# A change to a kernel

A Trainium2 kernel in raw Bass. Each change is traced through the code before it is run; then its result is given, and at the end why.

## The inputs

From the reference program:

~~~python
kernel_name = 'mk_gnn_preln_d2_gnn_r8_b9e438'
~~~

The reference program's inputs, by name, type and shape:

~~~text
x: float32 [6250, 128]
src: int32 [200000]
dst: int32 [200000]
edge_attr_64: float32 [200000, 64]
L0_gnn_W: float32 [128, 128]
L0_gnn_att: float32 [1, 4, 64]
L0_gnn_bias: float32 [128]
L1_gnn_W1: float32 [320, 256]
L1_gnn_b1: float32 [256]
L1_gnn_W2: float32 [256, 128]
L1_gnn_b2: float32 [128]
~~~

## The kernel

This version passes the check below. Parts that the changes do not touch are left out, as marked.

~~~python
from contextlib import ExitStack
import concourse.bass as bass
from concourse import mybir
F32 = mybir.dt.float32
BF16 = mybir.dt.bfloat16
I32 = mybir.dt.int32
F16 = mybir.dt.float16
ALU = mybir.AluOpType
ACT = mybir.ActivationFunctionType
X = mybir.AxisListType.X
P = 128
NODES, EDGES = 6250, 200000
D, HEADS, OC, ED, HID = 128, 4, 32, 64, 256
NB = -(-NODES // P)
NODES_P = NB * P
# ... lines 16 to 19 left out
BLK = P // 2
NBK = NODES_P // BLK
# ... lines 22 to 27 left out
F_SD, F_LOW, F_DLOW, F_DHIGH, F_IDX, REC = ED, ED + 4, ED + 5, ED + 6, ED + 7, ED + 8
FILL = 26
HF = HEADS + 1
HALF_ROW = 32
HG = G // 2
LK = HF * NB
# ... lines 34 to 54 left out
def freed(eng, sem, k, per=1):
    if not first(k, 2):
        eng.wait_ge(sem, (k - 1) * per)
class Chain:
    def __init__(self, eng, sem):
        self.eng, self.sem, self.n = eng, sem, 0
    def __call__(self, ins):
        self.n += 1
        ins.then_inc(self.sem, 1)
        self.eng.wait_ge(self.sem, self.n)
def row(ap, *dims):
    return ap.unsqueeze(1).to_broadcast(list(dims))
def col(ap, *dims):
    return ap.unsqueeze(len(dims) - 1).to_broadcast(list(dims))
def build(nc, x, src, dst, src_t, dst_t, ea, W, att, bias, W1, b1, W2, b2, out):
    dram = lambda name, shape, dt: nc.dram_tensor(name, shape, dt).ap()
# ... lines 71 to 75 left out
    h_d = dram("h_d", (NODES_P, D), F32)
    x2_d = dram("x2_d", (NODES_P, D), F32)
    q_d = dram("q_d", (NODES_P, HID), F32)
    src_v, dst_v = (a.rearrange("(p g j) -> p g j", p=P, j=G) for a in (src, dst))
    ea_v = ea.rearrange("(g p j) f -> g p j f", p=P, j=G)
    with ExitStack() as top:
        def sb(name, shape, dt, ctx=top):
            return ctx.enter_context(nc.sbuf_tensor(name, shape, dt))
        def pb(name, ctx, dt=F32):
            return ctx.enter_context(nc.psum_tensor(name, [P, 2048 // (4 if dt == F32 else 2)], dt))
        def sem(name):
            return top.enter_context(nc.semaphore(name))
# ... lines 88 to 105 left out
        with ExitStack() as edges:
# ... lines 107 to 118 left out
            with ExitStack() as ctx:
                FOUR = 4
                xs = sb("xs", [P, NB, D], F32, ctx)
                cent = sb("cent", [P, NB, D], F32, ctx)
                st = sb("st", [P, 4, NB], F32, ctx)
                hb = sb("hb", [P, D], F32, ctx)
                hT = sb("hT", [P, P], F32, ctx)
                hrow = sb("hrow", [P, D], F32, ctx)
                wx = sb("wx", [P, D + 2 * HEADS], F32, ctx)
# ... lines 128 to 145 left out
                s_in, s_int, s_iota = sem("inputs"), sem("ints_loaded"), sem("iota_ready")
# ... lines 147 to 157 left out
                def _(sp):
                    sp.dma_start(src_i[:, :, :], src_v).then_inc(s_int, 16)
                    sp.dma_start(xs[:, :, :], x.rearrange("(b p) d -> p b d", p=P)).then_inc(s_in, 16)
# ... lines 161 to 215 left out
                def _(v):
                    link = Chain(v, s_c)
# ... lines 218 to 223 left out
                    v.tensor_scalar(upper[:, :], part[:, 0:1], float(BLK), None, ALU.is_ge)
                    v.tensor_scalar(upper_col[:, :], iota[:, :], float(BLK), None, ALU.is_ge)
                    v.tensor_scalar(ident_b[:, :], iota[:, :], part[:, 0:1], None, ALU.is_equal)
                    v.tensor_scalar(not_below[:, :, :], row(iota[:, :], P, HG, P), part[:, 0:1], -3.0, ALU.is_ge, ALU.mult)
# ... lines 228 to 236 left out
                    v.tensor_scalar(in_half[:, :], upper[:, :], -float(BLK), part[:, 0:1], ALU.mult, ALU.add)
# ... lines 238 to 242 left out
                    v.tensor_scalar(mask[:, NB:LK].rearrange("p (h a) -> p h a", h=HEADS), row(pick[:, :], P, HEADS, NB),
# ... lines 244 to 258 left out
                    for s in range(2):
                        v.tensor_tensor(wa[:, s, :, :], wx[:, 0:D].rearrange("p (h c) -> p h c", h=HEADS),
                                        attb[:, :, s, :], ALU.mult)
                    link(v.memset(head[:, :, :], 0.0))
                    v.tensor_reduce(wx[:, D:D + 2 * HEADS], wa[:, :, :, :].rearrange("p s h c -> p (s h) c"),
                                    X, ALU.add).then_inc(s_wx, 1)
                    v.wait_ge(s_in, 16)
                    link(v.tensor_reduce(st[:, 0, :], xs[:, :, :], X, ALU.add))
                    link(v.tensor_scalar(st[:, 1, :], st[:, 0, :], 1.0 / D, None, ALU.mult))
                    v.tensor_tensor(cent[:, :, :], xs[:, :, :], col(st[:, 1, :], P, NB, D), ALU.subtract).then_inc(s_cent, 1)
# ... lines 269 to 278 left out
                    v.tensor_scalar(st[:, 3, :], st[:, 2, :], 1.0 / D, EPS, ALU.mult, ALU.add).then_inc(s_var, 1)
                    def onehot(g, par):
                        freed(v, s_hist, g)
                        tile = lambda a: a[:, bass.ds(g, 1), :].rearrange("p o j -> p (o j)")
                        v.tensor_tensor(oh_low[:, par, :, :], row(tile(low_src), P, P, G), iota_g[:, :, :], ALU.is_equal)
                        v.tensor_tensor(oh_high[:, par, :, :], col(tile(high_src), P, G, NB), row(iota_b[:, 0:NB], P, G, NB),
# ... lines 285 to 293 left out
                def _(pe):
                    def count(g, par, begin):
# ... lines 296 to 298 left out
                        for j in range(G):
                            mm = pe.matmul(hist[par][:, j * NB:G * NB], oh_low[:, par, :, j],
                                           row(oh_high[:, par, j, :], P, G - j, NB), start=(j == 0), stop=(j == G - 1),
                                           skip_group_check=True)
                        mm.then_inc(s_hist, 1)
                    def step(it):
# ... lines 305 to 307 left out
                        pe.transpose(tp[:, 0:P], hb[:, :], ident[:, :]).then_inc(s_t, 1)
# ... lines 309 to 313 left out
                        pe.matmul(mp[:, 0:D + 2 * HEADS], hT[:, :], wx[:, :], start=True, stop=True).then_inc(s_mm, 1)
# ... lines 315 to 321 left out
                def _(act):
                    act.dma_start(flat_i[:, 0, :], src_t.rearrange("(p c) -> p c", p=P)).then_inc(s_flat, 16)
                    act.dma_start(wx[:, 0:D], W).then_inc(s_attl, 16)
# ... lines 325 to 328 left out
                    def digit_rows(k):
                        act.wait_ge(s_fb, k + 1)
                        for r in range(3):
                            ins = act.activation(rows[:, 3 * k + r, :], bits[:, 2 + r, :], ACT.Copy)
                        ins.then_inc(s_row, 1)
                    meta_of = lambda f: meta[:, :, :, f].rearrange("p g j -> p (g j)")
                    act.wait_ge(s_sb, 1)
                    act.activation(meta_of(0), bits[:, 0, :], ACT.Copy)
# ... lines 337 to 340 left out
                    act.activation(meta_of(1), bits[:, 5, :], ACT.Copy)
                    act.activation(meta_of(2), bits[:, 6, :], ACT.Copy)
# ... lines 343 to 346 left out
                    def moved(it, k):
# ... lines 348 to 352 left out
                        act.activation(pre[:, k, :], hist[k % 2][:, 0:G * NB], ACT.Copy).then_inc(s_pre, 1)
                    def normed(it):
                        act.activation(hb[:, :], cent[:, bass.ds(it, 1), :].rearrange("p o d -> p (o d)"), ACT.Relu,
                                       scale=st[:, 1, bass.ds(it, 1)]).then_inc(s_h, 1)
                    def step(it, last=False):
# ... lines 358 to 361 left out
                        act.activation(hT[:, :], tp[:, 0:P], ACT.Copy).then_inc(s_hT, 1)
# ... lines 363 to 369 left out
                        act.activation(hrow[:, :], mp[:, 0:D], ACT.Copy)
                        act.activation(head[:, bass.ds(it, 1), 0:HEADS].rearrange("p o h -> p (o h)"), mp[:, D:D + HEADS], ACT.Copy)
                        act.activation(tab_sd[:, :, bass.ds(it, 1)].rearrange("p h o -> p (h o)"),
                                       mp[:, D + HEADS:D + 2 * HEADS], ACT.Copy).then_inc(s_ev, 1)
# ... lines 374 to 379 left out
            with ExitStack() as ctx:
                NBANK, DEEP = G // 2, 4
# ... lines 382 to 426 left out
                def _(act):
# ... lines 428 to 434 left out
                    def group(g, at, last=False):
                        if not first(g, DEEP):
                            act.wait_ge(s_sc[at], (g - at) * (4 * G))
                        act.dma_start(rec[:, at, :, 0:ED], ea_v[bass.ds(g, 1), :, :, :].rearrange("o p j f -> (o p) j f")
# ... lines 439 to 470 left out
                def _(v):
                    link = Chain(v, s_b)
# ... lines 473 to 497 left out
                    def table(g, par):
                        if not first(g):
                            v.wait_ge(s_tab, g)
                        v.tensor_tensor(tab[:, par, :, :], pre[:, par, :].rearrange("p (j a) -> p j a", j=G),
                                        row(tab[:, 1 - par, G - 1, :], P, G, NB), ALU.add).then_inc(s_tab, 1)
# ... lines 503 to 546 left out
                def _(pe):
                    def matched(g, par, k):
# ... lines 549 to 552 left out
                        for j in range(HG):
                            of = hx[0:R_DST, par, (k * HG + j) * P:(k * HG + j + 1) * P]
                            mm = pe.matmul(rk[k][:, j * P:(j + 1) * P], of, of, start=False, stop=True, skip_group_check=True)
                        mm.then_inc(s_rk, 1)
                    def looked(g, par, b):
                        if not first(g):
                            pe.wait_ge(s_red, (g - 1) * NBANK + (b + 1))
                        for k in range(2):
                            j = 2 * b + k
                            slots = slice(j * P, (j + 1) * P)
# ... lines 563 to 566 left out
                            mm = pe.matmul(to[:, NB:LK], low[:, par, 1, slots], tab_sd[:, :, :].rearrange("p h a -> p (h a)"),
                                           start=False, stop=True, skip_group_check=True)
                        mm.then_inc(s_lk, 1)
# ... lines 570 to 585 left out
        S = TILES
        pw = sb("pw", [P, NBK, HID], F32)
        agg = sb("agg", [P, NB, HID], F32)
        pw_flat = pw[:, :, :].rearrange("p b f -> p (b f)")
# ... lines 590 to 594 left out
        with ExitStack() as soft:
            with ExitStack() as ctx:
                CH = 4
# ... lines 598 to 614 left out
                s_in = [sem(f"fields_loaded{k}") for k in range(CH)]
# ... lines 616 to 624 left out
                def _(sp):
                    for k in range(CH):
                        sp.dma_start(fld[:, k * SC:(k + 1) * SC, :], recs[:, k * SC:(k + 1) * SC, F_SD:F_IDX]).then_inc(s_in[k], 16)
# ... lines 628 to 637 left out
                def _(pe):
                    def turned(k, both):
                        pe.wait_ge(s_endr, k + 1)
                        mm = pe.transpose(tps[0][0:HEADS, 0:P], ends[:, 0, :], ident[:, :])
                        if both:
                            mm = pe.transpose(tps[1][0:HEADS, 0:P], ends[:, 1, :], ident[:, :])
                        mm.then_inc(s_endt, 1)
                    def back(k, both):
                        pe.wait_ge(s_carr, k + 1)
                        mm = pe.transpose(tps[2][:, 0:HEADS], carT[:, 0, 0:P], ident[0:HEADS, 0:HEADS])
                        if both:
                            mm = pe.transpose(tps[2][:, HEADS:2 * HEADS], carT[:, 1, 1:P + 1], ident[0:HEADS, 0:HEADS])
                        mm.then_inc(s_cart, 1)
                    pe.wait_ge(s_ge, 1)
                    for k in range(4):
                        mm = pe.matmul(bp[k][0:HALF_ROW + 1, 0:part4], ones[0:NBK, 0:HALF_ROW + 1],
                                       rest[0:NBK, k * part4:(k + 1) * part4], start=True, stop=True)
                    mm.then_inc(s_bp, 1)
# ... lines 656 to 660 left out
                def _(act):
                    act.wait_ge(s_heads, 16 * NB)
                    act.dma_start(hd[:, :, :], head_d[0:SLOTS, :].rearrange("(p c) f -> p c f", p=P)).then_inc(s_hd, 16)
                    for k in range(CH):
                        act.wait_ge(s_in[k], 16)
                        at = slice(k * SC, (k + 1) * SC)
                        act.activation(low_dst[:, at], fld[:, at, DLOW], ACT.Copy)
                        act.activation(high_dst[:, at], fld[:, at, DHIGH], ACT.Copy).then_inc(s_ld, 1)
# ... lines 669 to 680 left out
                def _(v):
                    link = Chain(v, s_ch)
# ... lines 683 to 689 left out
                    for k in range(4):
                        ins = v.tensor_scalar(blk[:, k * part4:(k + 1) * part4], bp[k][0:HALF_ROW + 1, 0:part4], float(NBK - 1),
                                              None, ALU.min)
                    link(ins)
# ... lines 694 to 701 left out
                    for h in range(HEADS):
                        ins = v.tensor_tensor_scan(al[:, h, :], fwd[:, 0:S], hd[:, :, h], 0.0, ALU.mult, ALU.add)
                    link(ins)
# ... lines 705 to 712 left out
                    def exchange(k, op, both):
                        v.wait_ge(s_endt, k + 2)
                        for s in range(1 + both):
                            ins = v.tensor_copy(endsT[:, s, :], tps[s][0:HEADS, 0:P])
                        link(ins)
                        ins = v.tensor_tensor_scan(carT[:, 0, 1:P + 1], flagT[:, 0, 0:P], endsT[:, 0, :], 0.0, ALU.mult, op)
                        if both:
                            link(v.tensor_tensor_scan(carT[:, 1, 0:P][:, ::-1], flagT[:, 2, 0:P][:, ::-1], endsT[:, 1, ::-1], 0.0,
                                                      ALU.mult, op))
                            ins = v.tensor_tensor(carT[:, 1, 0:P], carT[:, 1, 0:P], flagT[:, 1, 0:P], ALU.mult)
                        ins.then_inc(s_carr, 1)
                    def carried(k, outs, op, both):
                        v.wait_ge(s_cart, k + 1)
                        link(v.tensor_copy(car[:, 0:1 + both, :].rearrange("p s h -> p (s h)"), tps[2][:, 0:(1 + both) * HEADS]))
                        for o, h in zip(outs, range(HEADS)):
                            ins = v.scalar_tensor_tensor(out=o, in0=from_first[:, :], scalar=car[:, 0, h:h + 1], in1=o,
                                                         op0=ALU.mult, op1=op)
                        link(ins)
# ... lines 731 to 742 left out
                    for k in range(CH):
                        v.wait_ge(s_in[k], 16)
                        at = slice(k * SC, (k + 1) * SC)
                        for h in range(HEADS):
                            ins = v.tensor_tensor(al[:, h, at], al[:, h, at], fld[:, at, h], ALU.add)
                        link(ins)
                        link(v.scalar_tensor_tensor(out=al[:, :, at], in0=al[:, :, at], scalar=SLOPE, in1=al[:, :, at],
                                                    op0=ALU.mult, op1=ALU.max))
                        for h in range(HEADS):
                            ins = v.tensor_tensor_scan(hd[:, at, h], no_head[:, at], al[:, h, at],
                                                       hd[:, k * SC - 1:k * SC, h] if k else 0.0, ALU.mult, ALU.max)
                        link(ins)
                    def spread():
                        for h in range(HEADS):
                            ins = v.tensor_tensor_scan(sc[:, h, ::-1], next_no_head[:, ::-1], hd[:, ::-1, h], 0.0, ALU.mult, ALU.max)
                        link(ins)
# ... lines 759 to 763 left out
                    link(v.tensor_scalar(low_out[:, :], low_in[:, :], BLK - 1, None, ALU.bitwise_and))
                    carried(1, [sc[:, h, :] for h in range(HEADS)], ALU.max, True)
                    for h in range(HEADS):
                        link(later(h, sc[:, h, :], ALU.max))
                        v.tensor_tensor(al[:, h, :], al[:, h, :], sc[:, h, :], ALU.subtract).then_inc(s_mr, 1)
                    v.tensor_copy(lowrow[:, :], low_out[:, :]).then_inc(s_lr, 1)
                    for h in range(HEADS):
                        v.wait_ge(s_exp, h + 1)
                        link(v.tensor_tensor(sc[:, h, :], sc[:, h, :], rest[:, :], ALU.mult))
                        link(v.tensor_tensor(sc[:, h, :], sc[:, h, :], al[:, h, :], ALU.add))
                        ins = v.tensor_tensor_scan(hd[:, :, h], no_head, sc[:, h, :], 0.0, ALU.mult, ALU.add)
                    link(ins)
                    spread()
                    exchange(2, ALU.add, True)
                    carried(2, [sc[:, h, :] for h in range(HEADS)], ALU.add, True)
                    for h in range(HEADS):
                        later(h, sc[:, h, :], ALU.add).then_inc(s_dn, 1)
                    v.wait_ge(s_ld, CH)
                    for h in range(HEADS):
                        v.wait_ge(s_r0, h + 1)
                        v.wait_ge(s_dn, h + 1)
                        link(v.tensor_tensor(line[HEADS], sc[:, h, :], line[h], ALU.mult))
                        link(v.scalar_tensor_tensor(out=sc[:, h, :], in0=line[HEADS], scalar=2.0, in1=line[h],
# ... lines 787 to 792 stand in the diff
            ENDS = [sum(SIZES[:c + 1]) for c in range(len(SIZES))]
            NC = len(SIZES)
            starts = [e - n for n, e in zip(SIZES, ENDS)]
            chunk = [slice(b, e) for b, e in zip(starts, ENDS)]
            ea_in = sb("g_ea", [P, 2, G, ED], F32, ctx)
            aux = sb("g_aux", [P, 2, G, REC - F_LOW], F32, ctx)
            lrow = sb("g_lrow", [P, 2, GE], BF16, ctx)
            mix = sb("g_mix", [P, 2, G, P], F32, ctx)
            oh = sb("g_oh", [P, 2, G, P], F32, ctx)
            qg = sb("g_q", [P, 2, G, HID], F32, ctx)
            hid = sb("g_hid", [P, PG, 2, HID], F32, ctx)
            minus = sb("g_minus", [P, 2, G], F32, ctx)
            one_col = sb("g_one", [P, 1], F32, ctx)
            tp = [pb(f"g_tp{k}", ctx) for k in range(2)]
            hp = [pb(f"g_hp{k}", ctx) for k in range(4)]
            ap = [pb(f"g_ap{k}", ctx) for k in range(2)]
            s_ld, s_lr, s_ix = ([sem(f"g_{n}_loaded{k}") for k in range(2)] for n in ("attributes", "rows", "index"))
            acc, qp, pp = ap[0], hp[0:2], hp[2:4]
            carve = lambda flat, at, n: flat[:, at:at + n]
            oh_w = carve(pw_flat, HEADS * S, 4 * G * HEADS * NB).rearrange("p (k j h a) -> p k j h a", k=4, j=G, h=HEADS)
            oh_low = carve(pw_flat, (2 * HEADS + 2) * S, 4 * GE).rearrange("p (k j q) -> p k j q", k=4, j=G)
            oh_high = carve(pw_flat, (2 * HEADS + 2) * S + 4 * GE, 4 * G * NB).rearrange("p (k j a) -> p k j a", k=4, j=G)
            x2 = carve(agg_flat, 0, NB * D).rearrange("p (b d) -> p b d", d=D)
            hh = carve(agg_flat, NB * D, NB * D).rearrange("p (b d) -> p b d", d=D)
# ... lines 817 to 826 stand in the diff
            d_dist, d_lo = sem("e_distances_ready"), sem("e_low_ready")
            s_x, s_hh, s_par, s_xb0 = sem("x_loaded"), sem("h_loaded"), sem("l1_weights_loaded"), sem("x_biased")
            s_pw, s_wg, s_nc = sem("w1c_loaded"), sem("sums_moved"), sem("l1_norm_chain")
# ... lines 830 to 836 stand in the diff
            s_tp, s_eaT, s_hp, s_pre = sem("g_turned"), sem("g_eaT_ready"), sem("g_product"), sem("g_pre_ready")
            s_hid, s_ap, s_agg = sem("g_hidden_ready"), sem("g_pair_summed"), sem("g_added")
            s_const, s_dist, s_neg = sem("g_constants"), sem("g_distances_ready"), sem("g_minus_ready")
            s_go2, s_tb, s_lb = sem("gather_begun"), sem("g_turn_begun"), sem("g_load_begun")
            block = ctx.enter_context(nc.Block())
            @block.sync
            def _(sp):
                def load(g, par):
                    one = bass.ds(g, 1)
                    recs = rec_d.rearrange("(g j p) f -> g p j f", p=P, j=G)[one, :, :, :].rearrange("o p j f -> (o p) j f")
                    if not first(g, 2):
                        sp.wait_ge(s_tp, g - 1)
                    sp.dma_start(ea_in[:, par, :, :], recs[:, :, 0:ED]).then_inc(s_ld[par], 16)
                    if not first(g, 2):
                        sp.wait_ge(s_dist, (g - 1) * 2)
                    sp.dma_start(lrow[ED:P, par, :], low_row_d.rearrange("(g e) -> g e", e=GE)[one, :]
                                 .to_broadcast([BLK, GE])).then_inc(s_lr[par], 16)
                    if not first(g, 2):
                        for u in range(PG):
                            sp.wait_ge(s_q[par][u], (g - par) * 16)
                        sp.sem_inc(s_lb, 1)
                        sp.wait_ge(s_oh, (g - 1) * 2)
                    sp.dma_start(aux[:, par, :, :], recs[:, :, F_LOW:REC]).then_inc(s_ix[par], 16)
                sp.dma_start(x2[:, :, :], x.rearrange("(b p) d -> p b d", p=P)).then_inc(s_x, 16)
                sp.dma_start(bias_b[:, :], bias.rearrange("(o f) -> o f", o=1).to_broadcast([P, D])).then_inc(s_par, 16)
                sp.dma_start(hh[:, :, :], h_d.rearrange("(b p) d -> p b d", p=P)).then_inc(s_hh, 16)
# ... lines 863 to 873 stand in the diff
            @block.gpsimd
# ... lines 875 to 884 stand in the diff
                    pool.sem_inc(s_go2, 1)
                    for j in range(G):
                        if j % 2 == 0 and not first(g, 2):
                            pool.wait_ge(s_hid, (g - 2) * PG + (j // 2 + 1))
                            pool.sem_inc(s_go2, 1)
                        pool.indirect_dma_start(qg[:, par, j, :], None, q_d,
                                                bass.IndirectOffsetOnAxis(ap=aux[:, par, j, F_IDX - F_LOW:REC - F_LOW].bitcast(I32), axis=0)
                                                ).then_inc(s_q[par][j // 2], 16)
                pairs(pool, gather, NGS)
            @block.vector
            def _(v):
                def weigh(g, at):
                    tile = lambda a: a[:, bass.ds(g * G, G)]
                    if not first(g, 4):
                        v.wait_ge(d_acc, g - 3)
                    v.tensor_tensor(oh_high[:, at, :, :], col(tile(high_dst), P, G, NB), row(iota[:, 0:NB], P, G, NB),
                                    ALU.is_equal).then_inc(d_hi, 1)
                    v.tensor_tensor(oh_low[:, at, 0:HG, :], col(low_dst[:, bass.ds(g * G, HG)], P, HG, P),
                                    row(iota[:, :], P, HG, P), ALU.is_equal)
                    v.wait_ge(d_hi, g + 1)
                    v.tensor_tensor(oh_w[:, at, :, :, :], oh_high[:, at, :, :].unsqueeze(2).to_broadcast([P, G, HEADS, NB]),
# ... lines 906 to 917 stand in the diff
                        by_head = hh[:, bs, :].rearrange("p b (h c) -> p b h c", h=HEADS)
# ... lines 919 to 924 stand in the diff
                        link(v.tensor_scalar(st[:, 1, bs], st[:, 0, bs], 1.0 / D, None, ALU.mult))
                    elif step == 3:
                        v.tensor_tensor(hh[:, bs, :], x2[:, bs, :], col(st[:, 1, bs], P, n, D), ALU.subtract).then_inc(s_cent, 1)
                    elif step == 4:
                        v.wait_ge(s_sq, c + 1)
                        link(v.tensor_reduce(st[:, 2, bs], sq[:, 0:n, :], X, ALU.add))
                        v.tensor_scalar(st[:, 3, bs], st[:, 2, bs], 1.0 / D, EPS, ALU.mult, ALU.add).then_inc(s_var, 1)
                    else:
                        v.wait_ge(s_std, c + 1)
                        v.reciprocal(st[:, 1, bs], st[:, 0, bs]).then_inc(s_rstd, 1)
                for step in range(6):
                    normalise(0, step)
                for c in range(NC):
                    for i in range(SIZES[c]):
                        b = chunk[c].start + i
                        v.scalar_tensor_tensor(out=x2[:, b, :], in0=b2_b[:, :], scalar=deg[:, b:b + 1], in1=x2[:, b, :],
                                               op0=ALU.mult, op1=ALU.add).then_inc(s_xb, 1)
                        for step in range(6):
# ... lines 943 to 950 stand in the diff
                    ins.then_inc(s_oh, 1)
                def add(g, par, u):
                    v.wait_ge(s_q[par][u], (g - par) * 16 + 32)
                    v.wait_ge(s_hp, g * PG + (u + 1))
                    v.tensor_tensor(qg[:, par, 2 * u:2 * u + 2, :], hp[u][:, :].rearrange("p (k f) -> p k f", k=2),
                                    qg[:, par, 2 * u:2 * u + 2, :], ALU.add).then_inc(s_pre, 1)
                def node_block(g, j):
                    return v.value_load(blk[HALF_ROW:HALF_ROW + 1, bass.ds(g * G + j, 1)], min_val=0, max_val=NB - 1)
                def collect(g, j, b):
                    v.wait_ge(s_ap, g * PG + (j // 2 + 1))
                    if not (first(g) and j == 0):
                        v.wait_ge(s_agg, g * G + j)
                    to = agg[:, bass.ds(b, 1), :].rearrange("p o f -> p (o f)")
                    v.tensor_tensor(to, to, ap[j // 2 % 2][:, j % 2 * HID:(j % 2 + 1) * HID], ALU.add).then_inc(s_agg, 1)
                def group(g, par, last=False):
                    for u in range(PG):
                        add(g, par, u)
                        sums = [(g, j) if j >= 0 else (g - 1, G + j) for j in (2 * u - 5, 2 * u - 4) if j >= 0 or not first(g)]
                        bs = [node_block(*at) for at in sums]
                        if len(sums) == 2:
                            collect(*sums[0], bs[0])
                        if not last and u >= 2:
# ... lines 973 to 975 left out
                        if sums:
                            collect(*sums[-1], bs[-1])
# ... lines 978 to 982 left out
                v.wait_ge(s_xs, 16 * NC)
# ... lines 984 to 995 left out
            def _(act):
                def turned_low(g, at):
                    if not first(g, 4):
                        act.wait_ge(d_acc, g - 3)
                    for j in range(HG, G):
                        ins = act.activation(oh_low[:, at, j, :], iota[:, :], ACT.Abs, bias=low_dst[:, bass.ds(g * G + j, 1)], scale=-1.0)
                    ins.then_inc(d_dist, 1)
# ... lines 1003 to 1006 left out
                act.wait_ge(d_acc, NGS)
                act.dma_start(pw[0:ED, :, :], W1[2 * D:2 * D + ED, :].unsqueeze(1).to_broadcast([ED, NBK, HID])).then_inc(s_pw, 16)
                def square(c):
                    act.wait_ge(s_cent, c + 1)
                    if c:
                        act.wait_ge(s_var, c)
                    act.activation(sq[:, 0:SIZES[c], :], hh[:, chunk[c], :], ACT.Square).then_inc(s_sq, 1)
                def root(c):
                    act.wait_ge(s_var, c + 1)
                    act.activation(st[:, 0, chunk[c]], st[:, 3, chunk[c]], ACT.Sqrt).then_inc(s_std, 1)
                def normed(b):
                    if b in starts:
                        act.wait_ge(s_rstd, starts.index(b) + 1)
                    if b >= 2:
                        act.wait_ge(s_t, b - 1)
                    act.activation(hb[:, b % 2, :], hh[:, b, :], ACT.Relu, scale=st[:, 1, b:b + 1]).then_inc(s_h, 1)
                square(0)
                root(0)
                normed(0)
                normed(1)
                for c in range(NC):
                    for i in range(SIZES[c]):
                        b = chunk[c].start + i
                        act.wait_ge(s_t, b + 1)
                        if b >= 2:
                            act.wait_ge(s_p, b - 1)
                        act.activation(hT[:, b % 2, :], tp[b % 2][:, 0:P], ACT.Copy).then_inc(s_hT, 1)
                        if c + 1 < NC and 3 * (SIZES[c] - 3) // 5 + 1 == i:
                            square(c + 1)
                        if c + 1 < NC and 4 * (SIZES[c] - 3) // 5 + 1 == i:
                            root(c + 1)
# ... lines 1038 to 1046 stand in the diff
                                          x2[:, chunk[c - 1], :]).then_inc(s_xs, 16)
                act.wait_ge(s_xb, NB)
                act.dma_start(x2_d[chunk[NC - 1].start * P:NB * P, :].rearrange("(b p) d -> p b d", p=P),
                              x2[:, chunk[NC - 1], :]).then_inc(s_xs, 16)
                def turned(g, par, k):
                    act.wait_ge(s_tp, g + 1)
                    if k == 0 and not first(g, 2):
                        act.wait_ge(s_hp, (g - 1) * PG)
                    act.activation(mix[0:ED, par, k:G:2, :], tp[par][k * ED:(k + 1) * ED, :].rearrange("p (j e) -> p j e", j=PG),
                                   ACT.Copy).then_inc(s_eaT, 1)
                def distance(g, par, half):
                    if half == 0:
                        act.wait_ge(s_lr[par], (g - par) * 8 + 16)
                    cols = slice(half * HG * P, (half + 1) * HG * P)
                    act.activation(mix[ED:P, par, half * HG:(half + 1) * HG, :].rearrange("p j q -> p (j q)"),
                                   lrow[ED:P, par, cols], ACT.Abs, bias=minus[ED:P, 0, 0:1]).then_inc(s_dist, 1)
                def turned_onehot(g, par, half):
                    act.wait_ge(s_dist, g * 2 + (half + 1))
                    at = mix[ED:P, par, half * HG:(half + 1) * HG, :].rearrange("p j q -> p (j q)")
                    act.activation(at, at, ACT.Relu, bias=one_col[ED:P, 0:1], scale=-1.0).then_inc(s_ohT, 1)
                def group(g, par, last=False):
                    for u in range(PG):
# ... lines 1069 to 1085 left out
                act.wait_ge(s_xs, 16 * NC)
                act.activation(agg[:, NB // 2:NB, :].rearrange("p b (s d) -> p (b s) d", d=P),
                               row(ones[:, :], P, 2 * (NB - NB // 2), P), ACT.Copy, scale=0.0).then_inc(s_az, 1)
# ... lines 1089 to 1093 left out
                group(NGS - 2, 0)
                group(NGS - 1, 1, last=True)
            @block.tensor
            def _(pe):
                def weighted(g, at):
                    pe.wait_ge(d_w, g + 1)
                    for j in range(G):
                        if j == HG:
                            pe.wait_ge(d_lo, g + 1)
                        mm = pe.matmul(acc[:, 0:HEADS * NB], oh_low[:, at, j, :],
                                       oh_w[:, at, j, :, :].rearrange("p h a -> p (h a)"),
                                       start=first(g) and j == 0, stop=isinstance(g, int) and g == NGS - 1 and j == G - 1,
                                       skip_group_check=True)
                    mm.then_inc(d_acc, 1)
                quads(pe, weighted, NGS)
                pe.wait_ge(s_par, 64)
                def turn_block(b):
                    if b >= 2:
                        pe.wait_ge(s_hT, b - 1)
                    pe.wait_ge(s_h, b + 1)
                    pe.transpose(tp[b % 2][:, 0:P], hb[:, b % 2, :], ident[:, :]).then_inc(s_t, 1)
                turn_block(0)
                for b in range(NB):
                    if b + 1 < NB:
                        turn_block(b + 1)
                    if b >= 2:
                        pe.wait_ge(s_qm, b - 1)
                    pe.wait_ge(s_hT, b + 1)
# ... lines 1122 to 1131 stand in the diff
                        pe.wait_ge(s_eaT, g * 2 - 2)
                    pe.sem_inc(s_tb, 1)
                    for u in range(PG):
                        mm = pe.transpose(tp[par][:, u * P:(u + 1) * P], ea_in[:, par, 2 * u:2 * u + 2, :].rearrange("p j f -> p (j f)"),
                                          ident[:, :])
                    mm.then_inc(s_tp, 1)
                def blocks_of(g, u):
                    return [pe.value_load(blk[0:1, bass.ds(g * G + 2 * u + k, 1)], min_val=0, max_val=NBK - 1) for k in range(2)]
                def hidden(g, par, u, b):
                    if u % 2 == 0:
                        pe.wait_ge(s_ohT, g * 2 + (u // 2 + 1))
                        if u == 0:
                            pe.wait_ge(s_eaT, g * 2 + 2)
                    if not first(g):
                        pe.wait_ge(s_pre, (g - 1) * PG + (u + 1))
                    for k in range(2):
                        mm = pe.matmul(hp[u][:, k * HID:(k + 1) * HID], mix[:, par, 2 * u + k, :],
                                       pw[:, bass.ds(b[k], 1), :].rearrange("p o f -> p (o f)"), start=True, stop=True)
                    mm.then_inc(s_hp, 1)
                def summed(g, par, u, begin=False):
                    if u % 2 == 0:
                        pe.wait_ge(s_oh, g * 2 + (u // 2 + 1))
# ... lines 1154 to 1156 left out
                    for k in range(2):
                        mm = pe.matmul(ap[u % 2][:, k * HID:(k + 1) * HID], oh[:, par, 2 * u + k, :], hid[:, u, k, :],
                                       start=True, stop=True)
                    mm.then_inc(s_ap, 1)
                def group(g, par, last=False):
                    for u in range(PG):
                        if u == PG - 1:
                            summed(g, par, 0, begin=first(g))
                        elif not first(g):
                            summed(g - 1, 1 - par, u + 1, begin=first(g - 1))
                        hidden(g, par, u, blocks_of(g, u))
                        if u == 0 and not last:
                            turn(g + 1, 1 - par)
                turn(0, 0)
                pe.wait_ge(s_wg, 1)
                pe.wait_ge(s_qm, NB)
                pe.wait_ge(s_pm, NB)
                pe.wait_ge(s_pw, 16)
                group(0, 0)
                group(1, 1)
                with pe.Fori(1, NGS // 2 - 1) as i:
                    group(i * 2, 0)
                    group(i * 2 + 1, 1)
                group(NGS - 2, 0)
                group(NGS - 1, 1, last=True)
                for u in range(1, PG):
                    summed(NGS - 1, 1, u)
# ... lines 1184 to 1211 stand in the diff
            def _(act):
                for b in range(NB):
                    act.wait_ge(s_t, b + 1)
                    if b >= DEEP:
                        act.wait_ge(s_op, b - DEEP + 1)
                    act.activation(aT[:, b % DEEP, :, :].rearrange("p s n -> p (s n)"), tp[b % DEEP][:, 0:2 * P], ACT.Copy
                                   ).then_inc(s_aT, 1)
            @block.tensor
            def _(pe):
                def turn(b):
                    if b >= DEEP:
                        pe.wait_ge(s_aT, b - DEEP + 1)
                    pe.sem_inc(s_tb, 1)
                    for s in range(2):
# ... lines 1226 to 1232 stand in the diff
                    if b >= 4:
                        pe.wait_ge(s_x, b - 3)
                    pe.wait_ge(s_aT, b + 1)
                    for s in range(2):
                        mm = pe.matmul(op[b % 4][:, 0:D], aT[:, b % DEEP, s, :], w2[:, s, :], start=(s == 0), stop=(s == 1))
                    mm.then_inc(s_op, 1)
def kernel(x, src, dst, edge_attr_64, L0_gnn_W, L0_gnn_att, L0_gnn_bias, L1_gnn_W1, L1_gnn_b1, L1_gnn_W2, L1_gnn_b2):
    import numpy as np
    import concourse.bacc as bacc
    from concourse.bass_utils import run_bass_kernel_spmd
    def padded(a, n, fill):
        a = np.asarray(a)
        return np.concatenate([a, np.full((n - a.shape[0],) + a.shape[1:], fill, a.dtype)])
    def turned(a):
        return a.reshape(NG, P, G).transpose(0, 2, 1).reshape(-1)
    def by_partition(a):
        return a.reshape(NG, P, G).transpose(1, 0, 2).reshape(-1)
    src_p, dst_p = padded(src, EDGES_P, NODES_P), padded(dst, EDGES_P, NODES_P)
    arrays = {
        "x": padded(x, NODES_P, 0), "src": by_partition(src_p), "dst": by_partition(dst_p), "src_t": turned(src_p), "dst_t": turned(dst_p),
        "ea": padded(edge_attr_64, EDGES_P, 0), "W": L0_gnn_W, "att": L0_gnn_att, "bias": L0_gnn_bias,
        "W1": L1_gnn_W1, "b1": L1_gnn_b1, "W2": L1_gnn_W2, "b2": L1_gnn_b2,
# ... lines 1255 to 1258 left out
    out = nc.dram_tensor("out", (NODES, D), F32, kind="ExternalOutput").ap()
# ... lines 1260 to 1262 left out
~~~

## The check

Each version is built for the chip and then run in the instruction-level simulator with its race detector on. The run must end, and the outputs must be finite and agree with the reference within bounds. A version can fail by a data race, a semaphore race, a deadlock, NaN or inf, wrong values, a read of memory that it has not written, or a refusal by the build. The simulator fills memory that was never written with NaN and refuses most reads of bytes that still belong to an earlier tile.

## Change 1, to the kernel above

~~~diff
--- before.py
+++ after.py
@@ -787,6 +787,8 @@
                                                     op0=ALU.subtract, op1=ALU.mult))
                         link(v.scalar_tensor_tensor(out=al[:, h, :], in0=al[:, h, :], scalar=-1.0, in1=sc[:, h, :],
                                                     op0=ALU.mult, op1=ALU.mult))
+        w2 = sb("w2", [P, 2, D], F32)
+        s_w2 = sem("w2_loaded")
         with ExitStack() as ctx:
             PG = G // 2
             SIZES = (5, 8, 12, 12, 12)
@@ -817,10 +819,10 @@
             qg_flat = qg[:, :, :, :].rearrange("p k j f -> p (k j f)")
             hid_flat = hid[:, :, :, :].rearrange("p u k f -> p (u k f)")
             w1 = carve(qg_flat, 0, 2 * HID).rearrange("p (s f) -> p s f", s=2)
-            qrow = carve(qg_flat, 2 * HID, 2 * HID).rearrange("p (s f) -> p s f", s=2)
-            hb = carve(qg_flat, 4 * HID, 2 * D).rearrange("p (s d) -> p s d", s=2)
-            hT = carve(qg_flat, 5 * HID, 2 * P).rearrange("p (s d) -> p s d", s=2)
-            sq = carve(qg_flat, 6 * HID, max(SIZES) * D).rearrange("p (b d) -> p b d", d=D)
+            qrow = carve(qg_flat, 2 * HID, 4 * HID).rearrange("p (s f) -> p s f", s=4)
+            hb = carve(qg_flat, 6 * HID, 2 * D).rearrange("p (s d) -> p s d", s=2)
+            hT = carve(qg_flat, 7 * HID, 2 * P).rearrange("p (s d) -> p s d", s=2)
+            sq = carve(qg_flat, 8 * HID, max(SIZES) * D).rearrange("p (b d) -> p b d", d=D)
             bias_b, b1_b, b2_b = carve(hid_flat, 0, D), carve(hid_flat, D, HID), carve(hid_flat, D + HID, D)
             st = carve(hid_flat, 2 * HID, 4 * NB).rearrange("p (k b) -> p k b", k=4)
             d_hi, d_w, d_acc = sem("e_high_ready"), sem("e_weights_ready"), sem("e_multiplied")
@@ -830,7 +832,7 @@
             s_cent, s_sq, s_var, s_std, s_rstd = (sem(f"l1_{k}") for k in ("centred", "squared", "var_ready", "std_ready", "rstd_ready"))
             s_h, s_t, s_hT = sem("l1_h_ready"), sem("l1_h_turned"), sem("l1_hT_ready")
             s_qr, s_p, s_qm, s_pm = sem("l1_q_ready"), sem("l1_p_ready"), sem("l1_q_moved"), sem("l1_p_moved")
-            s_qs = [sem(f"q_stored{k}") for k in range(2)]
+            s_qs = [sem(f"q_stored{k}") for k in range(4)]
             s_xb, s_xs = sem("x2_ready"), sem("x2_stored")
             s_q = [[sem(f"g_gathered{k}_{u}") for u in range(PG)] for k in range(2)]
             s_oh, s_ohT, s_az = sem("g_onehot_ready"), sem("g_onehotT_ready"), sem("agg_zeroed")
@@ -863,11 +865,12 @@
                 sp.dma_start(b1_b[:, :], b1.rearrange("(o f) -> o f", o=1).to_broadcast([P, HID])).then_inc(s_par, 16)
                 sp.dma_start(b2_b[:, :], b2.rearrange("(o f) -> o f", o=1).to_broadcast([P, D])).then_inc(s_par, 16)
                 sp.dma_start(w1[:, :, :], W1[0:2 * D, :].rearrange("(s d) f -> d s f", s=2)).then_inc(s_par, 16)
+                sp.dma_start(w2[:, :, :], W2.rearrange("(s p) d -> p s d", p=P)).then_inc(s_w2, 16)
                 load(0, 0)
                 load(1, 1)
                 for b in range(NB):
                     sp.wait_ge(s_qm, b + 1)
-                    sp.dma_start(q_d[b * P:(b + 1) * P, :], qrow[:, b % 2, :]).then_inc(s_qs[b % 2], 16)
+                    sp.dma_start(q_d[b * P:(b + 1) * P, :], qrow[:, b % 4, :]).then_inc(s_qs[b % 4], 16)
                 with sp.Fori(1, NGS // 2) as i:
                     load(i * 2, 0)
                     load(i * 2 + 1, 1)
@@ -875,10 +878,10 @@
             def _(pool):
                 pool.wait_ge(s_x, 16)
                 pool.wait_ge(s_par, 64)
-                for bs in chunk:
+                for bs in chunk[1:]:
                     pool.tensor_tensor(x2[:, bs, :], x2[:, bs, :], row(bias_b[:, :], P, bs.stop - bs.start, D), ALU.add).then_inc(s_xb0, 1)
-                pool.wait_ge(s_qs[0], 16 * (NB - NB // 2))
-                pool.wait_ge(s_qs[1], 16 * (NB // 2))
+                for k in range(4):
+                    pool.wait_ge(s_qs[k], 16 * len(range(k, NB, 4)))
                 pool.wait_ge(s_pm, NB)
                 def gather(g, par):
                     pool.wait_ge(s_ix[par], (g - par) * 8 + 16)
@@ -906,12 +909,14 @@
                                     al[:, :, bass.ds(g * G, G)].rearrange("p h j -> p j h")
                                     .unsqueeze(3).to_broadcast([P, G, HEADS, NB]), ALU.mult).then_inc(d_w, 1)
                 quads(v, weigh, NGS)
+                link = Chain(v, s_nc)
+                v.wait_ge(s_x, 16)
+                v.wait_ge(s_par, 64)
+                link(v.tensor_tensor(x2[:, chunk[0], :], x2[:, chunk[0], :], row(bias_b[:, :], P, SIZES[0], D), ALU.add))
                 v.wait_ge(d_acc, NGS)
                 v.tensor_copy(wgt[:, :, :].rearrange("p h a -> p (h a)"), acc[:, 0:HEADS * NB]).then_inc(s_wg, 1)
                 v.wait_ge(s_wg, 1)
                 v.wait_ge(s_hh, 16)
-                v.wait_ge(s_xb0, NC)
-                link = Chain(v, s_nc)
                 def normalise(c, step):
                     bs, n = chunk[c], SIZES[c]
                     if step == 0:
@@ -919,6 +924,8 @@
                         link(v.tensor_tensor(by_head, by_head, wgt[:, :, bs].rearrange("p h b -> p b h").unsqueeze(3)
                                              .to_broadcast([P, n, HEADS, OC]), ALU.mult))
                     elif step == 1:
+                        if c:
+                            v.wait_ge(s_xb0, c)
                         link(v.tensor_tensor(x2[:, bs, :], x2[:, bs, :], hh[:, bs, :], ALU.add))
                     elif step == 2:
                         link(v.tensor_reduce(st[:, 0, bs], x2[:, bs, :], X, ALU.add))
@@ -943,8 +950,10 @@
                             if c + 1 < NC and step * (SIZES[c] - 3) // 5 == i:
                                 normalise(c + 1, step)
                         v.wait_ge(s_p, b + 1)
-                        v.tensor_tensor(pw[ED:P, 2 * b:2 * b + 2, :], pp[b % 2][ED:P, :].rearrange("p (s f) -> p s f", s=2),
-                                        row(b1_b[ED:P, :], BLK, 2, HID), ALU.add).then_inc(s_pm, 1)
+                        for k in range(2):
+                            at = slice(k * BLK, (k + 1) * BLK)
+                            ins = v.tensor_tensor(pw[ED:P, 2 * b + k, :], pp[b % 2][at, 0:HID], b1_b[at, :], ALU.add)
+                        ins.then_inc(s_pm, 1)
                 def onehot(g, par, half):
                     for j in range(half * HG, (half + 1) * HG):
                         ins = v.tensor_scalar(oh[:, par, j, :], iota[:, :], aux[:, par, j, 0:1], None, ALU.is_equal)
@@ -1038,9 +1047,9 @@
                         if b + 2 < NB:
                             normed(b + 2)
                         act.wait_ge(s_qr, b + 1)
-                        if b >= 2:
-                            act.wait_ge(s_qs[b % 2], b // 2 * 16)
-                        act.activation(qrow[:, b % 2, :], qp[b % 2][:, 0:HID], ACT.Copy).then_inc(s_qm, 1)
+                        if b >= 4:
+                            act.wait_ge(s_qs[b % 4], b // 4 * 16)
+                        act.activation(qrow[:, b % 4, :], qp[b % 2][:, 0:HID], ACT.Copy).then_inc(s_qm, 1)
                         if c and i == 1:
                             act.wait_ge(s_xb, ENDS[c - 1])
                             act.dma_start(x2_d[chunk[c - 1].start * P:ENDS[c - 1] * P, :].rearrange("(b p) d -> p b d", p=P),
@@ -1122,10 +1131,7 @@
                     pe.matmul(qp[b % 2][:, 0:HID], hT[:, b % 2, :], w1[:, 1, :], start=True, stop=True).then_inc(s_qr, 1)
                     if b >= 2:
                         pe.wait_ge(s_pm, b - 1)
-                    for k in range(2):
-                        mm = pe.matmul(pp[b % 2][ED:P, k * HID:(k + 1) * HID], hT[:, b % 2, k * BLK:(k + 1) * BLK], w1[:, 0, :],
-                                       start=True, stop=True)
-                    mm.then_inc(s_p, 1)
+                    pe.matmul(pp[b % 2][:, 0:HID], hT[:, b % 2, :], w1[:, 0, :], start=True, stop=True).then_inc(s_p, 1)
                 def turn(g, par):
                     pe.wait_ge(s_ld[par], (g - par) * 8 + 16)
                     if not first(g, 2):
@@ -1184,28 +1190,31 @@
         with ExitStack() as ctx:
             DEEP = 2
             x2 = sb("x2_out", [P, NB, D], F32, ctx)
-            w2 = sb("w2", [P, 2, D], F32, ctx)
             aT = sb("aT", [P, DEEP, 2, P], F32, ctx)
             tp = [pb(f"o_tp{k}", ctx) for k in range(DEEP)]
             op = [pb(f"o_op{k}", ctx) for k in range(4)]
-            s_in, s_op, s_x, s_o = sem("o_inputs"), sem("o_product"), sem("o_row_ready"), sem("o_stored")
+            parts, stores = (0, 4, 12, 24, 36, NB), (0, 18, 32, 41, 46, NODES // P)
+            s_in = [sem(f"o_rows_loaded{k}") for k in range(len(parts) - 1)]
+            s_op, s_x, s_o = sem("o_product"), sem("o_row_ready"), sem("o_stored")
             s_t, s_aT = sem("o_turned"), sem("o_aT_ready")
             block = ctx.enter_context(nc.Block())
-            full_b, half_b = NODES // P, NB // 2
+            full_b = NODES // P
             @block.sync
             def _(sp):
-                sp.dma_start(w2[:, :, :], W2.rearrange("(s p) d -> p s d", p=P)).then_inc(s_in, 16)
-                sp.dma_start(x2[:, :, :], x2_d.rearrange("(b p) d -> p b d", p=P)).then_inc(s_in, 16)
-                sp.wait_ge(s_x, half_b)
-                sp.dma_start(out[0:half_b * P, :].rearrange("(b p) d -> p b d", p=P), x2[:, 0:half_b, :]).then_inc(s_o, 16)
+                rows_of = lambda a, lo, hi: a[lo * P:hi * P, :].rearrange("(b p) d -> p b d", p=P)
+                for k in range(len(parts) - 1):
+                    sp.dma_start(x2[:, parts[k]:parts[k + 1], :], rows_of(x2_d, parts[k], parts[k + 1])).then_inc(s_in[k], 16)
+                for k in range(len(stores) - 1):
+                    sp.wait_ge(s_x, stores[k + 1])
+                    sp.dma_start(rows_of(out, stores[k], stores[k + 1]), x2[:, stores[k]:stores[k + 1], :]).then_inc(s_o, 16)
                 sp.wait_ge(s_x, NB)
-                sp.dma_start(out[half_b * P:full_b * P, :].rearrange("(b p) d -> p b d", p=P), x2[:, half_b:full_b, :]).then_inc(s_o, 16)
                 sp.dma_start(out[full_b * P:NODES, :], x2[0:NODES - full_b * P, full_b, :]).then_inc(s_o, 16)
-                sp.wait_ge(s_o, 48)
+                sp.wait_ge(s_o, 16 * len(stores))
             @block.vector
             def _(v):
-                v.wait_ge(s_in, 32)
                 for b in range(NB):
+                    if b in parts:
+                        v.wait_ge(s_in[parts.index(b)], 16)
                     v.wait_ge(s_op, b + 1)
                     v.tensor_tensor(x2[:, b, :], x2[:, b, :], op[b % 4][:, 0:D], ALU.add).then_inc(s_x, 1)
             @block.scalar
@@ -1226,7 +1235,7 @@
                         mm = pe.transpose(tp[b % DEEP][:, s * P:(s + 1) * P], agg[:, b, s * P:(s + 1) * P], ident[:, :])
                     mm.then_inc(s_t, 1)
                 turn(0)
-                pe.wait_ge(s_in, 32)
+                pe.wait_ge(s_w2, 16)
                 for b in range(NB):
                     if b + 1 < NB:
                         turn(b + 1)
~~~

### Trace

1. The hunks in order.
   - `w2` (2*128*4 = 1024 bytes a partition) moves to the top context, and `s_w2` is new there.
   - The `qg_flat` carves shift: `qrow` gets 4 slots, and `hb`, `hT`, `sq` move up.
   - `s_qs` becomes 4 semaphores.
   - sp loads `w2` and stores `qrow` modulo 4.
   - Pool biases only `chunk[1:]` and waits on four `s_qs`.
   - Vector biases chunk 0; its `s_xb0` wait moves into step 1.
   - The `pw` build becomes two adds from 64-partition halves of `pp`.
   - act uses the `qrow` ring of 4.
   - PE does one full 128-row `pp` matmul.
   - The output block gets split loads and stores, and PE waits on `s_w2`.

2. Carve sizes. `hp` has four banks indexed by `u in range(PG)`, so PG = 4 and G = 8. `qg_flat` has 2*8*256 = 4096 floats = 16*HID. `w1` is 0-2 HID, `qrow` 2-6, `hb` 6-7 (2*128 = 256), `hT` 7-8, and `sq` 8 to 14 (12*128 = 1536 = 6 HID). There is no overlap and no overrun.

3. Are those carves dead before the gathers overwrite `qg`? Pool waits for every `s_qs` total and `s_pm` >= NB. `s_pm` 49 follows the last p matmul, the last reader of `hT` and `w1`; `hb` was read by transposes before that, and `sq` by step 4 of the Vector queue before that. The region is free.

4. The `qrow` ring. act at b = 4 waits `s_qs[0]` >= 16, the store of b = 0. At b = 25 it waits `s_qs[1]` >= 96, stores 1,5,9,13,17,21: six. At b = 48 it waits `s_qs[0]` >= 192, twelve stores, b = 0..44. The store for b is issued only after `s_qm` b+1, which follows that wait, so one semaphore never has two stores in flight. Pool's totals: `len(range(0,49,4))` = 13 gives 208, the others 12 give 192. sp makes the same number of stores. The waits can be met exactly.

5. The bias split. Could Vector read bytes not yet loaded? It waits `s_x` 16 and `s_par` 64; sp puts four increments on `s_par` (`bias_b`, `b1_b`, `b2_b`, `w1`), so 64 means all landed. Chunk 0 is blocks 0-4; Pool writes 5-48, disjoint. `link` waits for the add before step 1 of chunk 0. For c = 1, `v.wait_ge(s_xb0, 1)` matches Pool's first add, on `chunk[1]`; for c = 4 it needs 4, Pool's last. The count agrees.

6. What else did the removed `s_xb0` >= NC wait cover? The `b2_b` add on `x2[:, b, :]` follows step 1 of b's chunk on the same queue, so Pool's add for it is done. act's `x2_d` store waits `s_xb`. Pool's reads of `bias_b` precede its gathers on its own queue, and Vector has waited for 4 by the last chunk, before any group work reuses `hid`. `st` starts at 2*HID, past `bias_b`, `b1_b` and `b2_b` (512 floats). `Chain(v, s_nc)` is merely created earlier, with its count still starting at 0. Nothing is left unordered.

7. The p product. Old: half k of the nodes at partitions 64-127, columns k*HID. New: `pp[b % 2][:, 0:HID]` has row n = node b*128+n, from `hT[:, b % 2, :]` (K=128, M=128) and `w1[:, 0, :]` (N=256, 1024 bytes, inside one bank). Vector for k = 0 reads partitions 0-63 and writes `pw[64:128, 2b]`; for k = 1 it reads 64-127 and writes `pw[64:128, 2b+1]`. Block 2b holds nodes b*128..+63, the same mapping as before.

8. Is k = 0 legal, with inputs starting at partition 0 and the output at 64? One input is PSUM and one SBUF, both starting in quadrant 0; the Trainium skill's Vector page warns about two SBUF inputs in different quadrants and permits one PSUM tensor input, and its held() model treats the output's start quadrant separately. The kernel itself crosses halves on act with `mix[0:ED...]` from `tp[par][k*ED...]`. `b1_b` is broadcast to all 128 partitions, so rows 0-63 are written. 64 partitions from 64 end at 128.

9. PSUM and `hT` reuse. PE waits `s_pm` >= b-1 before overwriting the bank used at b-2. The increment sits on the second add; the Trainium skill gives Vector's queue as strict FIFO, so the first add's read precedes it. At b = 2 the wait is 1, both adds of b = 0. `hT` slot reuse waits `s_p` >= b-1, and `s_p` still rides on the last matmul using the slot. `start=True` covers the whole written range.

10. `pw` aliasing. The upper half is written by Vector after `d_acc` >= NGS, as the old add was, and the lower half by act's DMA, different partitions.

11. `w2`. It is entered at the 8-space level, after `soft` closes, and stays live through the output block. sp writes it in the L1 block; PE waits `s_w2` >= 16 before the first product. Space: `pw` 100352 + `agg` 50176 = 150528; ctx is 4096+256+4096+8192+8192+16384+8192+64+4 = 49476 with GE = 1024; sum 200004, plus 1024 = 201028, against about 212992. That leaves 11964 for the remaining top tensors (`blk`, `ident`, `iota`, `wgt`, `deg` and so on), whose declarations are left out, so the total cannot be closed. Semaphores grow by 1+2+4 = 7; the full count is likewise in unseen lines.

12. Output block loads. `parts` gives five loads with one semaphore each; Vector waits at b = 0, 4, 12, 24, 36, and 49 is never reached. b = 3 is in 0-3, b = 12 in 12-23, b = 48 in 36-48. `x2_d` was stored and awaited through `s_xs` in the previous block.

13. Output block stores. Ends are 18, 32, 41, 46, 48, each waiting `s_x` at its end; then `s_x` >= 49 and the 106-row tail, 6250-6144. That is six DMAs, 96 = 16*`len(stores)`. Only the full total is awaited, so partial counts cannot mislead. Rows 0..6249 are covered once. PE needs no x2 load; `op` reuse is by `s_x` >= b-3.

14. Weighing: no fault emerged. The riskiest new access is Vector's cross-half read of `pp` into `pw`, closed by the row mapping in step 7 and the `s_p`/`s_pm` pair; the open matter is the SBUF total and semaphore count. The forecast is a run that ends with correct values.

Verdict before the run: it passes the check (chance of passing: 87 in 100).

### Result

The version passed the check. It also gave the right result on a Trainium2 chip.

## Why change 1 passed

A near version failed with a data race:

~~~text
PsumBankConflict: PSUM bank conflict (core 0): DVE READ(g_hp0) and the earlier Activation READ(g_hp0) both use PSUM bank 2, partitions 0-31, and nothing orders them: the earlier instruction is Activation instruction #2510 and engine DVE is only synchronized with Activation instructions through #2508.
Prior Instruction I-4666 : ACT Activation wait:S[l1_products_ready]>=1 out=[dt.float32@g_q_set+512:[[4096, 128], [1, 256]]] in=[dt.float32@g_hp0_set+256:[[512, 128], [1, 256]], 0, 1, 0] func=ActivationFunctionType.Copy  update:S[l1_q_moved]++1
[cut]
~~~

From that version to this one (the hunks that bear on the fault; 2 others are left out):

~~~diff
--- before.py
+++ after.py
@@ -810,5 +810,5 @@
             ap = [pb(f"g_ap{k}", ctx) for k in range(2)]
             s_ld, s_lr, s_ix = ([sem(f"g_{n}_loaded{k}") for k in range(2)] for n in ("attributes", "rows", "index"))
-            acc = ap[0]
+            acc, qp, pp = ap[0], hp[0:2], hp[2:4]
             carve = lambda flat, at, n: flat[:, at:at + n]
             oh_w = carve(pw_flat, HEADS * S, 4 * G * HEADS * NB).rearrange("p (k j h a) -> p k j h a", k=4, j=G, h=HEADS)
@@ -950,8 +950,8 @@
                             if c + 1 < NC and step * (SIZES[c] - 3) // 5 == i:
                                 normalise(c + 1, step)
-                        v.wait_ge(s_qp, b + 1)
+                        v.wait_ge(s_p, b + 1)
                         for k in range(2):
                             at = slice(k * BLK, (k + 1) * BLK)
-                            ins = v.tensor_tensor(pw[ED:P, 2 * b + k, :], hp[b % 4][at, 0:HID], b1_b[at, :], ALU.add)
+                            ins = v.tensor_tensor(pw[ED:P, 2 * b + k, :], pp[b % 2][at, 0:HID], b1_b[at, :], ALU.add)
                         ins.then_inc(s_pm, 1)
                 def onehot(g, par, half):
@@ -1047,8 +1047,8 @@
                         if b + 2 < NB:
                             normed(b + 2)
-                        act.wait_ge(s_qp, b + 1)
+                        act.wait_ge(s_qr, b + 1)
                         if b >= 4:
                             act.wait_ge(s_qs[b % 4], b // 4 * 16)
-                        act.activation(qrow[:, b % 4, :], hp[b % 4][:, HID:2 * HID], ACT.Copy).then_inc(s_qm, 1)
+                        act.activation(qrow[:, b % 4, :], qp[b % 2][:, 0:HID], ACT.Copy).then_inc(s_qm, 1)
                         if c and i == 1:
                             act.wait_ge(s_xb, ENDS[c - 1])
@@ -1126,10 +1126,11 @@
                     if b + 1 < NB:
                         turn_block(b + 1)
-                    if b >= 4:
-                        pe.wait_ge(s_qm, b - 3)
-                        pe.wait_ge(s_pm, b - 3)
+                    if b >= 2:
+                        pe.wait_ge(s_qm, b - 1)
                     pe.wait_ge(s_hT, b + 1)
-                    pe.matmul(hp[b % 4][:, :], hT[:, b % 2, :], w1[:, :, :].rearrange("p s f -> p (s f)"), start=True, stop=True
-                              ).then_inc(s_qp, 1)
+                    pe.matmul(qp[b % 2][:, 0:HID], hT[:, b % 2, :], w1[:, 1, :], start=True, stop=True).then_inc(s_qr, 1)
+                    if b >= 2:
+                        pe.wait_ge(s_pm, b - 1)
+                    pe.matmul(pp[b % 2][:, 0:HID], hT[:, b % 2, :], w1[:, 0, :], start=True, stop=True).then_inc(s_p, 1)
                 def turn(g, par):
                     pe.wait_ge(s_ld[par], (g - par) * 8 + 16)
~~~

The easiest break was in the L1 products, where ScalarE moves q while VectorE adds `b1_b` to p with no wait between them. The change keeps `acc, qp, pp = ap[0], hp[0:2], hp[2:4]`. `qrow` is filled from `qp[b % 2][:, 0:HID]`, and the new half-by-half adds read `pp[b % 2][at, 0:HID]`. The two readers therefore use different PSUM banks. Reuse of each bank is closed separately: PE waits `s_qm` >= b-1 before the q matmul and `s_pm` >= b-1 before the p matmul.

The near version put both products in one bank by a single matmul into `hp[b % 4][:, :]`. Both readers then waited on the same `s_qp` >= b+1. ScalarE read columns from `HID` while VectorE read columns from 0. The message names this pair: an Activation read of `g_hp0_set+256` and a DVE read of `g_hp0`, bank 2, partitions 0-31, unordered. Disjoint columns do not help.

The deciding rule comes from the PSUM skill page and the message: two engines may not touch one bank and quadrant at once, reads against reads included.

The trace in hindsight. The forecast was right. Steps 7 and 9 came nearest the deciding point: the row mapping, and bank reuse through `s_pm` >= b-1. No step asked whether ScalarE's q read and VectorE's p read share a bank, so the likeliest fault was left untested.

Step 8 is false in its source: "the Vector page warns about two SBUF inputs in different quadrants and permits one PSUM tensor input". The limit of one PSUM tensor input stands on the PSUM page.

The recounted numbers hold: 208 and 192 for `s_qs`, 49476 and 201028 bytes, 96 for `s_o`. Step 11 rested on left-out declarations. The result settles its open SBUF total and semaphore count, and the chip run supports the cross-half add of step 8.

To carry over. When a change reshapes matmul products that ScalarE and VectorE evacuate separately, check which PSUM bank and quadrant each reader touches, and whether anything orders the two reads if they share one.
